# A change to a kernel

A Trainium2 kernel in raw Bass. Each change is traced through the code before it is run; then its result is given, and at the end why.

## The inputs

From the reference program:

~~~python
kernel_name = 'mk_flamingo_gated_d2_seqx_r8_74b1d4'
~~~

The reference program's inputs, by name, type and shape:

~~~text
x: float32 [4, 256, 256]
itok_BxS_13_99985: int32 [4, 256]
ctx_2048: float32 [4, 256, 256]
g_xattn: float32 [2]
g_ffn: float32 [2]
L0_ffn_w_gate: float32 [1024, 256]
L0_ffn_w_up: float32 [1024, 256]
L0_ffn_w_down: float32 [256, 1024]
L1_xattn_Wq: float32 [256, 2048]
L1_xattn_Wk: float32 [256, 2048]
L1_xattn_Wv: float32 [256, 2048]
L1_xattn_Wo: float32 [2048, 256]
L1_ffn_gate_w: float32 [32, 256]
L1_ffn_gate_bias: float32 [32]
L1_ffn_fc1_w: float32 [128, 256]
L1_ffn_fc2_w: float32 [256, 128]
L1_ffn_w1: float32 [32, 128, 128]
L1_ffn_w2: float32 [32, 128, 128]
L1_ffn_shared_up_w: float32 [512, 256]
L1_ffn_shared_down_w: float32 [256, 512]
~~~

## The kernel

This version passes the check below. Parts that the changes do not touch are left out, as marked.

~~~python
import concourse.bass as bass
from concourse import mybir
from contextlib import ExitStack
def flamingo_two_layer_kernel(nc, x, ids, ctx_t, g_xattn, g_ffn, w_gate_t, w_up_t, w_down_t,
                              w_blocks, gate_w_t, gate_bias, fc1_t, fc2_t, w1_t, w2_t,
                              shared_up_t, shared_down_t, ident_in, had_in, cw_scratch, k_scratch, v_scratch, out, batches):
    F32, F32R, BF16, I32 = mybir.dt.float32, mybir.dt.float32r, mybir.dt.bfloat16, mybir.dt.int32
    ALU, ACT, AX = mybir.AluOpType, mybir.ActivationFunctionType, mybir.AxisListType
    P = 128
    T, D = x.shape
    NB = batches
    S = T // NB
    NT = T // P
    DC = D // P
    NG = 2
    GN = NT // NG
    GT = T // NG
    GB = NB // NG
    INTER = w_gate_t.shape[1]
    IC = INTER // P
    NH = 4 * w_blocks.shape[1]
    NU = NG * NH
    E = gate_w_t.shape[1]
    NGRP, TOPG = 4, 2
    EG = E // NGRP
    SI = shared_up_t.shape[1]
    SC = SI // P
    LN_EPS, Q_EPS = 1e-5, 1e-5
    ROUTED_SCALE = 2.5
    TOK_PER_EXPERT = 12500 // NB
    ROUND = 12582912.0
    RSQRT_GUESS = float(0x5F3759DF - 2**31)
    QK_SCALE = float(P) ** -0.5
    W_COUNT = float(INTER * D)
    CW_LEAST = 1e-30
    ctx = ExitStack()
    with ctx:
        def sb(name, shape, dt=F32, where=None):
            return (where or ctx).enter_context(nc.sbuf_tensor(name, shape, dt))
        def sem(name):
            return ctx.enter_context(nc.semaphore(name))
# ... lines 42 to 45 left out
        cT_hi = sb("cT_hi", [P, DC, NB * S], F32R)
        cT_lo = sb("cT_lo", [P, DC, NB * S], F32R)
# ... lines 48 to 50 left out
        zeros = sb("zeros", [P, 512], F32R)
# ... lines 52 to 71 left out
        blk_raw = [sb(f"blk_raw{i}", [P, 4 * D], F32, early) for i in range(2)]
        kv_w_hi = [sb(f"kv_w_hi{i}", [P, 4 * D], F32R, early) for i in range(2)]
        kv_w_lo = [sb(f"kv_w_lo{i}", [P, 4 * D], F32R, early) for i in range(2)]
        kv_out = [sb(f"kv_out{i}", [P, 512], F32, early) for i in range(4)]
        wq_hi, wq_lo, wo_hi, wo_lo = [None] * 4, [None] * 4, [None] * 4, [None] * 4
        def head_weights(q, where):
            wq_hi[q] = sb(f"wq_hi{q}", [P, 4 * D], F32R, where)
            wq_lo[q] = sb(f"wq_lo{q}", [P, 4 * D], F32R, where)
            wo_hi[q] = sb(f"wo_hi{q}", [P, 4 * D], F32R, where)
            wo_lo[q] = sb(f"wo_lo{q}", [P, 4 * D], F32R, where)
        head_weights(1, early)
        region = ExitStack()
        cT_raw = sb("cT_raw", [P, DC, NB * S], F32, region)
# ... lines 85 to 153 left out
        before = sb("before", [P, NGRP, NGRP], F32, region)
# ... lines 155 to 186 left out
        e_hi = [sb(f"e_hi{i}", [P, T], F32R, part) for i in range(2)]
        e_lo = [sb(f"e_lo{i}", [P, T], F32R, part) for i in range(2)]
        yl = sb("yl", [P, T], F32, part)
        part.close()
        region.close()
        ps = ctx.enter_context(nc.psum_tensor("ps", [P, 8, 512], F32))
        ld_const, ld_had, ld_ids, ld_ctx, ld_gates = sem("ld_const"), sem("ld_had"), sem("ld_ids"), sem("ld_ctx"), sem("ld_gates")
        ld_x = [sem(f"ld_x{g}") for g in range(NG)]
        ld_w = [sem(f"ld_w{i}") for i in range(3)]
        ld_small = sem("ld_small")
        ld_blk = [sem(f"ld_blk{i}") for i in range(2)]
        ld_k = [sem(f"ld_k{i}") for i in range(2)]
        ld_v = [sem(f"ld_v{i}") for i in range(2)]
# ... lines 200 to 209 left out
        ctx_hi_done, ctx_done = sem("ctx_hi_done"), sem("ctx_done")
        a_filled, a_first_copied, a_taken = sem("a_filled"), sem("a_first_copied"), sem("a_taken")
# ... lines 212 to 218 left out
        fly_step, fly_done = sem("fly_step"), sem("fly_done")
        scales_ready = sem("scales_ready")
        fT_filled, fT_hi_done, fT_done = sem("fT_filled"), sem("fT_hi_done"), sem("fT_done")
        had_filled, s2_ready, q2_done, q2_clipped = sem("had_filled"), sem("s2_ready"), sem("q2_done"), sem("q2_clipped")
        q2T_filled, q2T_done, y1_filled, y1_taken = sem("q2T_filled"), sem("q2T_done"), sem("y1_filled"), sem("y1_taken")
        small_split = sem("small_split")
        blk_hi_done, blk_done = sem("blk_hi_done"), sem("blk_done")
        kv_filled, kv_taken = sem("kv_filled"), sem("kv_taken")
        k_hi_done, k_done, v_hi_done, v_done = sem("k_hi_done"), sem("k_done"), sem("v_hi_done"), sem("v_done")
        q_filled, q_hi_done, q_done = sem("q_filled"), sem("q_hi_done"), sem("q_done")
        s_filled, max_done, exp_done, rsum_done, probs_done = (
            sem("s_filled"), sem("max_done"), sem("exp_done"), sem("rsum_done"), sem("probs_done"))
        p_filled, p_hi_done, p_done = sem("p_filled"), sem("p_hi_done"), sem("p_done")
# ... lines 232 to 247 left out
        N_BANK = [0, 6]
        U_BANK = [4, 5, 0, 1]
        Y3_BANK = [6, 7, 3, 2]
        U_PAIR = [4, 6, 2]
        FRONT = [("N", 0), ("L", 0), ("X", 0), ("U", 0), ("N", 1), ("U", 1), ("U", 2), ("L", 1), ("U", 3),
                 ("B", 0), ("X", 1)] + [("U", n) for n in range(SC, NG * SC)]
        BLOCKS = [("K", 0), ("V", 0), ("Q", 0), ("O", 0), ("K", 1), ("V", 1), ("K", 2), ("Q", 1), ("V", 2), ("O", 1), ("Q", 2),
                  ("K", 3), ("O", 2), ("V", 3), ("Q", 3), ("V", 0), ("O", 3), ("K", 1), ("V", 1), ("K", 2), ("V", 2),
                  ("K", 3), ("V", 3)]
        STEP_OF_BLOCK = {0: 10, 1: 11, 2: 12, 3: 13, 4: 14, 5: 15, 6: 16, 7: 17, 9: 18, 11: 19, 13: 20, 15: 21, 17: 22}
        UNITS, SLOT, SLOT_ENDS = [], {}, {}
        for j, (kind, quad) in enumerate(BLOCKS):
            if kind in "KV":
                SLOT[j] = len(SLOT) % 2
                again = (kind, quad) in BLOCKS[:j]
                halves = [0, 1] if (kind, quad) == ("K", 0) else [1] if again else [0]
                UNITS += [(kind, quad, n, g, j) for g in halves for n in range(4)]
                SLOT_ENDS[j] = len(UNITS)
        NF = len(UNITS)
        FILLS = {"a11": 1, "y2": 1, "y6": 4, "g0": 2, "g1": 1, "f0": 6, "g2": 1, "f1": 2, "d4": 0, "d5": 1, "c6": 1, "d6": 2}
        FRONT_UNITS = sum(FILLS.values())
        for k in range(FRONT_UNITS, NF):
            FILLS["me"[(k - FRONT_UNITS) % 2] + str((k - FRONT_UNITS) // 2)] = 1
        FILL_AT = {}
        for key, n in FILLS.items():
            FILL_AT[key] = range(sum(map(len, FILL_AT.values())), sum(map(len, FILL_AT.values())) + n)
        def fills(key):
            return FILL_AT.get(key, ())
        def fill_bank(k):
            if k in FILL_AT["y2"] or k in FILL_AT["y6"]:
                return 4 + k % 2
            return k % 2 if k < FRONT_UNITS else 1 - (k - FRONT_UNITS) % 2
        def stored_by(u):
            g, quad = u // NH, u % NH // 4
            return max(k for k, (kind, q, n, half, j) in enumerate(UNITS)
                       if q == quad and half == g and (kind == "V" or n == u % 4))
        STAGES = [("G", 0), ("U", 0), ("H", 2), ("C", 3), ("F", 1), ("D", 3)]
        FFN = [("Q", 0)]
# ... lines 286 to 308 left out
        def block_parts(j):
            kind, quad = BLOCKS[j]
            if kind == "Q":
                return wq_hi[quad], wq_lo[quad]
            if kind == "O":
                return wo_hi[quad], wo_lo[quad]
            return kv_w_hi[SLOT[j]], kv_w_lo[SLOT[j]]
        @block.sync
        def _(sp):
            sp.dma_start(xr[:, 0:GN, :], x[0:GT, :].rearrange("(n p) d -> p n d", p=P)).then_inc(ld_x[0], 16)
            sp.dma_start(eye[:, :], ident_in).then_inc(ld_const, 16)
            sp.dma_start(cT_raw[:, :, :], ctx_t.rearrange("(c p) n -> p c n", p=P)).then_inc(ld_ctx, 16)
            sp.dma_start(xr[:, GN:NT, :], x[GT:T, :].rearrange("(n p) d -> p n d", p=P)).then_inc(ld_x[1], 16)
            sp.dma_start(ids_row[:, :], ids.rearrange("(a t) -> a t", a=1).broadcast_to([P, T])).then_inc(ld_ids, 16)
            sp.dma_start(ids_col[:, :], ids.rearrange("(n p) -> p n", p=P),
                         allow_slow_non_contiguous=True).then_inc(ld_ids, 16)
            sp.dma_start(gl[:, 0:2], g_xattn.rearrange("(a t) -> a t", a=1).broadcast_to([P, 2])).then_inc(ld_gates, 16)
            sp.dma_start(gl[:, 2:4], g_ffn.rearrange("(a t) -> a t", a=1).broadcast_to([P, 2])).then_inc(ld_gates, 16)
            for i, (w, c) in enumerate(((w_gate_t, DC), (w_up_t, DC), (w_down_t, IC))):
                sp.dma_start(wraw[i][:, :].rearrange("p (c n) -> p c n", c=c),
                             w.rearrange("(c p) n -> p c n", p=P)).then_inc(ld_w[i], 16)
            def load_block(j):
                kind, quad = BLOCKS[j]
                if j >= 2:
                    sp.wait_ge(blk_done, j - 1)
                sp.dma_start(blk_raw[j % 2][:, :], w_blocks["KVQO".index(kind), quad]).then_inc(ld_blk[j % 2], 16)
            load_block(0)
            load_block(1)
            sp.dma_start(had_raw[:, :, :], had_in).then_inc(ld_had, 16)
            sp.dma_start(fc1_raw[:, :, :], fc1_t.rearrange("(c p) n -> p c n", p=P)).then_inc(ld_small, 16)
            sp.dma_start(gw_raw[:, :, :], gate_w_t.rearrange("(c p) n -> p c n", p=P)).then_inc(ld_small, 16)
            sp.dma_start(fc2[:, :], fc2_t).then_inc(ld_small, 16)
            sp.dma_start(gbias[:, :], gate_bias.rearrange("(a t) -> a t", a=1).broadcast_to([P, E])).then_inc(ld_small, 16)
            def store(key):
                for k in fills(key):
                    kind, quad, n, g, j = UNITS[k]
                    sp.wait_ge(kv_taken, k + 1)
                    if kind == "K":
                        dst, src = k_scratch[g, 4 * quad + n], kv_out[k % 4][:, :]
                    else:
                        dst = v_scratch[g, 4 * quad:4 * quad + 4, :, n, :].rearrange("h p d -> p h d")
                        src = kv_out[k % 4][:, :].rearrange("p (h d) -> p h d", h=4)
                    sp.dma_start(dst, src).then_inc(kv_stored[k % 4], 16)
            def load_head(u, what):
                last = stored_by(u)
                for b in range(4):
                    sp.wait_ge(kv_stored[b], 16 * len(range(b, last + 1, 4)))
                raw, scratch, done, ld = (k_raw, k_scratch, k_done, ld_k) if what == "K" else (v_raw, v_scratch, v_done, ld_v)
                if u >= 2:
                    sp.wait_ge(done, u - 1)
                src = scratch[u // NH, u % NH]
                sp.dma_start(raw[u % 2][:, :], src if what == "K" else src.rearrange("p n d -> p (n d)")).then_inc(ld[u % 2], 16)
            store("a11")
            load_block(2)
            store("y2")
            load_block(3)
            store("y6")
            load_block(4)
            store("g0")
# ... lines 368 to 421 left out
        def _(pool):
            steps = [0]
            def own(ins):
                steps[0] += 1
                ins.then_inc(pool_step, 1)
                pool.wait_ge(pool_step, steps[0])
            nc.gpsimd.memset(ones[:, :], 1.0).then_inc(set_up, 1)
            nc.gpsimd.memset(zeros[:, :].bitcast(F32), 0.0).then_inc(set_up, 1)
            def high(dst, src):
                return nc.gpsimd.tensor_tensor(dst, src, zeros[:, 0:1].bitcast(F32).to_broadcast([P, src.shape[1]]), ALU.add)
            def block_low(j):
                pool.wait_ge(blk_hi_done, j + 1)
                hi, lo = block_parts(j)
                nc.gpsimd.tensor_tensor(lo[:, :], blk_raw[j % 2][:, :], hi[:, :].bitcast(F32), ALU.subtract).then_inc(blk_done, 1)
            def key_low(u):
                pool.wait_ge(k_hi_done, u + 1)
                nc.gpsimd.tensor_tensor(k_lo[u % 2][:, :], k_raw[u % 2][:, :], k_hi[u % 2][:, :].bitcast(F32),
                                        ALU.subtract).then_inc(k_done, 1)
            def value_low(u):
                pool.wait_ge(v_hi_done, u + 1)
                nc.gpsimd.tensor_tensor(v_lo[u % 2][:, :], v_raw[u % 2][:, :], v_hi[u % 2][:, :].bitcast(F32),
                                        ALU.subtract).then_inc(v_done, 1)
            pool.wait_ge(ld_ids, 32)
            for e in range(1, NB):
                nc.gpsimd.tensor_scalar(ge_row[:, e - 1, :], ids_row[:, :], float(e * TOK_PER_EXPERT), None, ALU.is_ge)\
                    .then_inc(masks_ready, 1)
            block_low(0)
            for i in range(3):
                if i == 2:
                    block_low(1)
                pool.wait_ge(wscale_done, 1)
                own(nc.gpsimd.tensor_scalar(wraw[i][:, :], wraw[i][:, :], wscale[:, i:i + 1], ROUND, ALU.mult, ALU.add))
                own(nc.gpsimd.tensor_scalar(wraw[i][:, :], wraw[i][:, :], ROUND + 1.0, ROUND - 1.0, ALU.min, ALU.max))
                nc.gpsimd.tensor_scalar(wq8[i][:, :], wraw[i][:, :], -ROUND, 1.0, ALU.add, ALU.mult).then_inc(w_ternary, 1)
            pool.wait_ge(ld_small, 64)
            nc.gpsimd.tensor_copy(gw_hi[:, :, :], gw_raw[:, :, :])
            own(nc.gpsimd.tensor_copy(fc1_hi[:, :, :], fc1_raw[:, :, :]))
            nc.gpsimd.tensor_tensor(gw_lo[:, :, :], gw_raw[:, :, :], gw_hi[:, :, :].bitcast(F32), ALU.subtract)
            nc.gpsimd.tensor_tensor(fc1_lo[:, :, :], fc1_raw[:, :, :], fc1_hi[:, :, :].bitcast(F32), ALU.subtract).then_inc(small_split, 1)
            pool.wait_ge(scales_ready, 1)
            block_low(2)
            block_low(3)
            for n in range(NT):
                pool.wait_ge(inner_done, n + 1)
                if n:
                    pool.wait_ge(fly_done, n)
                half = INTER // 2
                src = inner[:, n % 2, :]
                nc.gpsimd.tensor_tensor(fly[:, 0:half], src[:, 0:half], src[:, half:INTER], ALU.add)
                nc.gpsimd.tensor_tensor(fly[:, half:INTER], src[:, 0:half], src[:, half:INTER], ALU.subtract).then_inc(fly_step, 1)
                pool.wait_ge(fly_step, n + 1)
                f = fly[:, :].rearrange("p (a two c) -> p a two c", a=2, two=2)
                d = src.rearrange("p (a two c) -> p a two c", a=2, two=2)
                nc.gpsimd.tensor_tensor(d[:, :, 0], f[:, :, 0], f[:, :, 1], ALU.add)
                nc.gpsimd.tensor_tensor(d[:, :, 1], f[:, :, 0], f[:, :, 1], ALU.subtract).then_inc(fly_done, 1)
                if n < 2:
                    block_low(4 + n)
                elif n == 3:
                    block_low(6)
                elif n == 5:
                    key_low(0)
                elif n == 6:
                    value_low(0)
                elif n == 7:
                    key_low(1)
            pool.wait_ge(h_ready, NG + 1)
            block_low(7)
            block_low(8)
            block_low(9)
            def normalise(u, b):
                pool.wait_ge(rsum_done, GB * u + b + 1)
                nc.gpsimd.tensor_tensor(probs[:, b, :, :], probs[:, b, :, :],
                                        rsum[:, b, :].unsqueeze(2).to_broadcast([P, 2, S]), ALU.mult).then_inc(probs_done, 1)
            for u in range(NU):
# ... lines 496 to 501 left out
                if u in STEP_OF_BLOCK:
                    block_low(STEP_OF_BLOCK[u])
            pool.wait_ge(y2_filled, 4)
            nc.gpsimd.memset(before[:, :, :], 0.0).then_inc(set_up, 1)
            pool.wait_ge(set_up, 3)
            for a in range(1, NGRP):
                last = nc.gpsimd.memset(before[:, a, 0:a], 1.0)
# ... lines 509 to 514 left out
            def shared_lows(g):
                for n in range(g * SC, (g + 1) * SC):
                    s = slice(g * GT, (g + 1) * GT)
                    pool.wait_ge(su_taken, n + 1)
                    nc.gpsimd.tensor_tensor(s_lo[:, n % SC, s], s_sq[:, n % 2, :], s_hi[:, n % SC, s].bitcast(F32), ALU.subtract)\
                        .then_inc(s_done, 1)
            shared_lows(0)
            def split_w1(pair):
                b = pair % 2
                pool.wait_ge(ld_w1[b], 16 * (pair // 2 + 1))
                if pair >= 2:
                    pool.wait_ge(up_filled, 2 * pair - 2)
                own(high(w1_hi[b][:, :, :].rearrange("p e n -> p (e n)"), w1_raw[b][:, :, :].rearrange("p e n -> p (e n)")))
                nc.gpsimd.tensor_tensor(w1_lo[b][:, :, :], w1_raw[b][:, :, :], w1_hi[b][:, :, :].bitcast(F32),
                                        ALU.subtract).then_inc(w1_split, 1)
            def split_w2(pair):
                b = pair % 2
                pool.wait_ge(ld_w2[b], 16 * (pair // 2 + 1))
                if pair >= 2:
                    pool.wait_ge(down_done, 2 * pair - 2)
                own(high(w2_hi[b][:, :, :].rearrange("p e n -> p (e n)"), w2_raw[b][:, :, :].rearrange("p e n -> p (e n)")))
                nc.gpsimd.tensor_tensor(w2_lo[b][:, :, :], w2_raw[b][:, :, :], w2_hi[b][:, :, :].bitcast(F32),
                                        ALU.subtract).then_inc(w2_split, 1)
# ... lines 538 to 546 left out
        def _(act):
            def norm_hi(k, g, bank):
                act.wait_ge(hT_filled, k * NG + g + 1)
                nc.scalar.activation(hT_hi[:, :, g * GT:(g + 1) * GT], ps[:, bank:bank + 2, :], ACT.Copy).then_inc(hT_hi_done, 1)
            def block_high(j):
                act.wait_ge(ld_blk[j % 2], 16 * (j // 2 + 1))
                if j in SLOT:
                    earlier = [m for m in SLOT if m < j and SLOT[m] == SLOT[j]]
                    if earlier:
                        act.wait_ge(kv_filled, SLOT_ENDS[earlier[-1]])
                nc.scalar.activation(block_parts(j)[0][:, :], blk_raw[j % 2][:, :], ACT.Copy).then_inc(blk_hi_done, 1)
            def take(key):
                for k in fills(key):
                    act.wait_ge(kv_filled, k + 1)
                    if k >= 4:
                        act.wait_ge(kv_stored[k % 4], 16 * (k // 4))
                    nc.scalar.activation(kv_out[k % 4][:, :], ps[:, fill_bank(k), :], ACT.Copy).then_inc(kv_taken, 1)
            act.wait_ge(ld_ctx, 16)
            nc.scalar.activation(cT_hi[:, :, :], cT_raw[:, :, :], ACT.Copy).then_inc(ctx_hi_done, 1)
            norm_hi(0, 0, 6)
            def sum_weight(i):
                act.wait_ge(ld_w[i], 16)
                return nc.scalar.activation(wq8[i][:, :], wraw[i][:, :], ACT.Abs, accum_out=wsum[:, i:i + 1])
            def first_expert(g):
                act.wait_ge(a_filled, NB * g + 1)
                nc.scalar.activation(a_sel[:, g, :, :], ps[:, 2:4, :], ACT.Copy).then_inc(a_first_copied, 1)
            sum_weight(0)
            sum_weight(1)
            first_expert(0)
            act.wait_ge(ld_gates, 32)
            nc.scalar.activation(tg[:, :], gl[:, :], ACT.Tanh).then_inc(tanh_done, 1)
            block_high(0)
            norm_hi(0, 1, 6)
            sum_weight(2).then_inc(wsum_done, 1)
            act.wait_ge(ld_had, 16)
            nc.scalar.activation(had[:, :, :].rearrange("p a n -> p (a n)"), had_raw[:, :, :].rearrange("p a n -> p (a n)"), ACT.Copy)\
                .then_inc(had_copied, 1)
            for g in range(NG):
# ... lines 585 to 588 left out
                act.wait_ge(a_taken, (NB - 1) * (g + 1))
                nc.scalar.activation(a_silu[:, :, :], a_sel[:, g, :, :], ACT.Silu).then_inc(a_silu_done, 1)
                act.wait_ge(z_ready, g + 1)
                nc.scalar.activation(z_hi[:, g, :, :], a_sel[:, g, :, :], ACT.Copy).then_inc(z_hi_done, 1)
            take("y2")
            block_high(2)
            block_high(3)
            take("y6")
            def tokens_back(g):
                act.wait_ge(q1T_filled, g + 1)
                b = pair_of["Q", g]
                nc.scalar.activation(qT[:, g, :, :], ps[:, b:b + 2, :], ACT.Copy, bias=-ROUND).then_inc(q1T_done, 1)
            def key_high(u):
                act.wait_ge(ld_k[u % 2], 16 * (u // 2 + 1))
                nc.scalar.activation(k_hi[u % 2][:, :], k_raw[u % 2][:, :], ACT.Copy).then_inc(k_hi_done, 1)
            def value_high(u):
                act.wait_ge(ld_v[u % 2], 16 * (u // 2 + 1))
                nc.scalar.activation(v_hi[u % 2][:, :], v_raw[u % 2][:, :], ACT.Copy).then_inc(v_hi_done, 1)
            def query_high(u):
                act.wait_ge(q_filled, u + 1)
                nc.scalar.activation(qT_hi[u % 2][:, :], ps[:, Q_BANK[u == 1], :], ACT.Copy, scale=QK_SCALE).then_inc(q_hi_done, 1)
            tokens_back(0)
            for i in range(NT + 3):
                if i < NT:
                    act.wait_ge(gate_filled, i + 1)
                    b = pair_of["G", i]
                    nc.scalar.activation(inner[:, i % 2, :], ps[:, b:b + 2, :], ACT.Silu, scale=c_gate[:, i:i + 1])\
                        .then_inc(silu_done, 1)
                    take("g" + str(i))
                if i < 1:
                    block_high(4)
                if i == GN - 1:
                    tokens_back(1)
                if 0 <= i - 3 < NT:
                    act.wait_ge(q2T_filled, i - 2)
                    b = pair_of["C", i - 3]
                    nc.scalar.activation(q2T[:, :, :], ps[:, b:b + 2, :], ACT.Copy, bias=-ROUND).then_inc(q2T_done, 1)
                if 0 <= i - 1 < NT:
                    act.wait_ge(fT_filled, i)
                    b = pair_of["F", i - 1]
                    nc.scalar.activation(fT_hi[:, :, :], ps[:, b:b + 2, :], ACT.Copy).then_inc(fT_hi_done, 1)
                if i == 1:
                    take("f0")
                    block_high(5)
                if 0 <= i - 2 < NT:
                    act.wait_ge(s2_ready, i - 1)
                    b = pair_of["H", i - 2]
                    nc.scalar.activation(q2[:, :], ps[:, b:b + 2, :], ACT.Copy,
                                         scale=am2[:, i % 2, 2:3], bias=ROUND).then_inc(q2_done, 1)
                if i == 2:
                    take("f1")
                    block_high(6)
                elif i == 5:
                    key_high(0)
                elif i == 6:
                    value_high(0)
                elif i == 7:
                    key_high(1)
# ... lines 647 to 657 left out
            def exponent(u, b):
                act.wait_ge(max_done, GB * u + b + 1)
                for t in range(2):
                    last = nc.scalar.activation(probs[:, b, t, :], ps[:, S_BANK[b], t * S:(t + 1) * S], ACT.Exp,
                                                bias=nmax[:, b, t:t + 1], accum_out=esum[:, b, t:t + 1])
                last.then_inc(exp_done, 1)
            def probs_high(u, b):
                act.wait_ge(p_filled, GB * u + b + 1)
                nc.scalar.activation(pT_hi[:, b, :, :].rearrange("p k q -> p (k q)"), ps[:, P_BANK[b], :], ACT.Copy).then_inc(p_hi_done, 1)
            def output_high(u):
                act.wait_ge(o_filled, u + 1)
                nc.scalar.activation(oT_hi[u % 2][:, :], ps[:, O_BANK, :], ACT.Copy).then_inc(o_hi_done, 1)
# ... lines 670 to 723 left out
        def _(dve):
            steps = [0]
            V = nc.vector
            def own(ins):
                steps[0] += 1
                ins.then_inc(dve_step, 1)
                dve.wait_ge(dve_step, steps[0])
            def stats(n):
                return V.bn_stats(st[:, n, :], xr[:, n, :])
            def factors_begin(t0, t1):
                for n in range(t0, t1):
                    last = V.bn_aggr(mv[:, n, :], st[:, n, :])
                own(last)
                v, y = ln_v[:, t0:t1], ln_y[:, t0:t1]
                own(V.tensor_scalar(v, mv[:, t0:t1, 1], LN_EPS, None, ALU.add))
                own(V.tensor_scalar(ln_i[:, t0:t1], v.bitcast(I32), 1, None, ALU.logical_shift_right))
                own(V.tensor_scalar(y.bitcast(I32), ln_i[:, t0:t1], -1.0, RSQRT_GUESS, ALU.mult, ALU.add))
            def newton(t0, t1, count):
                v, y, t = ln_v[:, t0:t1], ln_y[:, t0:t1], ln_t[:, t0:t1]
                for _ in range(count):
                    own(V.scalar_tensor_tensor(t, y, 0.5, y, ALU.mult, ALU.mult))
                    own(V.tensor_tensor(t, t, v, ALU.mult))
                    own(V.scalar_tensor_tensor(y, t, 1.5, y, ALU.subtract, ALU.mult))
            def factors(t0, t1):
                factors_begin(t0, t1)
                newton(t0, t1, 3)
            def scaled(g):
                for n in range(g * GN, (g + 1) * GN):
                    last = V.tensor_scalar(h[:, n, :], xr[:, n, :], mv[:, n, 0:1], ln_y[:, n:n + 1], ALU.subtract, ALU.mult)
                return last
            def norm(g, counted=0):
                for n in range(g * GN + counted, (g + 1) * GN):
                    last = stats(n)
                own(last)
                factors(g * GN, (g + 1) * GN)
                return scaled(g)
            def norm_lo(k, g, bank):
                dve.wait_ge(hT_hi_done, k * NG + g + 1)
                s = slice(g * GT, (g + 1) * GT)
                V.tensor_tensor(hT_lo[:, :, s], ps[:, bank:bank + 2, :], hT_hi[:, :, s].bitcast(F32), ALU.subtract).then_inc(hT_done, 1)
            dve.wait_ge(ld_x[0], 16)
            norm(0).then_inc(h_ready, 1)
            dve.wait_ge(ctx_hi_done, 1)
            V.tensor_tensor(cT_lo[:, :, :], cT_raw[:, :, :], cT_hi[:, :, :].bitcast(F32), ALU.subtract).then_inc(ctx_done, 1)
            norm_lo(0, 0, 6)
            dve.wait_ge(ld_x[1], 16)
            norm(1).then_inc(h_ready, 1)
            dve.wait_ge(ld_ids, 32)
            for e in range(1, NB):
                last = V.tensor_scalar(ge_col[:, e - 1, :], ids_col[:, :], float(e * TOK_PER_EXPERT), None, ALU.is_ge)
# ... lines 774 to 778 left out
            def gates_and_means():
                dve.wait_ge(tanh_done, 1)
                own(V.tensor_scalar(tgm[:, :, :], tgm[:, :, :], tg[:, 0:1], None, ALU.mult))
                dve.wait_ge(wtot_filled, 1)
                own(V.tensor_scalar(wmean[:, :], ps[:, 7, 0:3], 1.0 / W_COUNT, Q_EPS, ALU.mult, ALU.max))
                V.tensor_scalar(fdown[:, :], wmean[:, 2:3], tg[:, 2:3], 1.0 / 128.0, ALU.mult, ALU.mult)
                V.reciprocal(wscale[:, :], wmean[:, :]).then_inc(wscale_done, 1)
# ... lines 786 to 840 left out
            def query_low(u):
                dve.wait_ge(q_hi_done, u + 1)
                V.scalar_tensor_tensor(qT_lo[u % 2][:, :], ps[:, Q_BANK[u == 1], :], QK_SCALE, qT_hi[u % 2][:, :].bitcast(F32),
                                       ALU.mult, ALU.subtract).then_inc(q_done, 1)
            def probs_low(u, b):
                dve.wait_ge(p_hi_done, GB * u + b + 1)
                V.tensor_tensor(pT_lo[:, b, :, :].rearrange("p k q -> p (k q)"), ps[:, P_BANK[b], :],
                                pT_hi[:, b, :, :].rearrange("p k q -> p (k q)").bitcast(F32), ALU.subtract).then_inc(p_done, 1)
            def output_low(u):
                dve.wait_ge(o_hi_done, u + 1)
                V.tensor_tensor(oT_lo[u % 2][:, :], ps[:, O_BANK, :], oT_hi[u % 2][:, :].bitcast(F32), ALU.subtract).then_inc(o_done, 1)
            def take_max(u, b):
                dve.wait_ge(s_filled, GB * u + b + 1)
                V.tensor_reduce(nmax[:, b, :], ps[:, S_BANK[b], :].rearrange("p (t k) -> p t k", t=2), AX.X, ALU.max,
                                negate=True).then_inc(max_done, 1)
            def invert_sum(u, b):
                dve.wait_ge(exp_done, GB * u + b + 1)
                V.reciprocal(rsum[:, b, :], esum[:, b, :]).then_inc(rsum_done, 1)
            def add_attention(g):
                for n in range(g * GN, (g + 1) * GN):
                    dve.wait_ge(y2_filled, n // 2 + 1)
                    V.scalar_tensor_tensor(xr[:, n, :], ps[:, Y_BANK[n % GN // 2], (n % 2) * D:(n % 2 + 1) * D], tg[:, 1:2],
                                           xr[:, n, :], ALU.mult, ALU.add).then_inc(y2_taken, 1)
                    if n % GN:
                        dve.wait_ge(y2_taken, n)
                        stats(n - 1)
                dve.wait_ge(y2_taken, (g + 1) * GN)
                return stats((g + 1) * GN - 1)
# ... lines 869 to 950 left out
            def split_latent(g):
                dve.wait_ge(xl_hi_done, g + 1)
                V.tensor_tensor(xl_lo[:, g * GT:(g + 1) * GT], ps[:, 3, :], xl_hi[:, g * GT:(g + 1) * GT].bitcast(F32),
                                ALU.subtract).then_inc(xl_done, 1)
# ... lines 955 to 1012 left out
            def root(e):
                u = U_PAIR[e % 3]
                dve.wait_ge(up_filled, e + 1)
                dve.wait_ge(ld_cw[e % 4], 16 * (e // 4 + 1))
                if e >= 2:
                    dve.wait_ge(e_sq_done, e - 1)
                V.scalar_tensor_tensor(e_r[e % 2][:, :], ps[:, u:u + 2, :].rearrange("p b t -> p (b t)"), 0.0, cw_row[e % 4][:, :],
                                       ALU.max, ALU.mult).then_inc(root_done, 1)
            def low(e):
                u = U_PAIR[e % 3]
                dve.wait_ge(e_hi_done, e + 1)
                dve.wait_ge(e_sq_done, e + 1)
                if e >= 2:
                    dve.wait_ge(down_done, e - 1)
                V.tensor_tensor(e_lo[e % 2][:, :], ps[:, u:u + 2, :].rearrange("p b t -> p (b t)"), e_hi[e % 2][:, :].bitcast(F32),
                                ALU.subtract).then_inc(e_lo_done, 1)
# ... lines 1029 to 1039 left out
        def _(pe):
            mm = nc.tensor.matmul
            def product(dst, lhs, rhs, first=True, last=True, check=True):
                (l_hi, l_lo), (r_hi, r_lo) = lhs, rhs
                kw = {} if check else {"skip_group_check": True}
                mm(dst, l_lo, r_hi, start=first, stop=False, **kw)
                mm(dst, l_hi, r_lo, start=False, stop=False, **kw)
                return mm(dst, l_hi, r_hi, start=False, stop=last, **kw)
            def both(hi, lo, *at):
                return hi[at], lo[at]
            A = slice(None)
            def transpose_norm(k, g, bank):
                pe.wait_ge(h_ready, k * NG + g + 1)
                for c in range(DC):
                    for j in range(GN):
                        last = nc.tensor.transpose(ps[:, bank + c, j * P:(j + 1) * P], h[:, g * GN + j, c * P:(c + 1) * P], ident)
                last.then_inc(hT_filled, 1)
            def fill_units(key):
                for k in fills(key):
                    kind, quad, n, g, j = UNITS[k]
                    u = int(key[1:])
                    pe.wait_ge(blk_done, j + 1)
                    if k >= FRONT_UNITS:
                        if key[0] == "e":
                            pe.wait_ge(q_done, u + 3)
                        elif u == 0:
                            pe.wait_ge(q_done, 2)
                        elif u == 1:
                            pe.wait_ge(kv_taken, FILL_AT["m0"][0] + 1)
                        else:
                            pe.wait_ge(o_done, u - 1)
                    elif k >= 2:
                        pe.wait_ge(kv_taken, k - 1)
                    elif key == "y2":
                        pe.wait_ge(a_taken, (NB - 1) * NG)
                    if key == "g0":
                        pe.wait_ge(y0_taken, NT)
                    elif key == "d5":
                        wait_freed(last_user[0])
                    w, tokens = both(kv_w_hi[SLOT[j]], kv_w_lo[SLOT[j]], A, A), both(cT_hi, cT_lo, A)
                    for c in range(DC):
                        if kind == "K":
                            at = slice((n * DC + c) * P, (n * DC + c + 1) * P)
                            lhs, rhs = both(*w, A, at), both(*tokens, A, c, slice(g * GT, (g + 1) * GT))
                        else:
                            t = g * GN + n
                            lhs, rhs = both(*tokens, A, c, slice(t * P, (t + 1) * P)), both(*w, A, slice(c * 512, (c + 1) * 512))
                        last = product(ps[:, fill_bank(k), :], lhs, rhs, c == 0, c == DC - 1)
                    last.then_inc(kv_filled, 1)
            def query(u):
                g, quad, n = u // NH, u % NH // 4, u % 4
                pe.wait_ge(hT_done, NG + g + 1)
                pe.wait_ge(blk_done, BLOCKS.index(("Q", quad)) + 1)
                if u < 2:
                    pe.wait_ge(kv_taken, FRONT_UNITS)
                elif fills("e" + str(u - 3)):
                    pe.wait_ge(kv_taken, fills("e" + str(u - 3))[-1] + 1)
                else:
                    pe.wait_ge(q_done, u if u > 2 else 1)
                for c in range(DC):
                    at = slice((n * DC + c) * P, (n * DC + c + 1) * P)
# ... lines 1101 to 1103 left out
            def scores(u, b):
                pe.wait_ge(q_done, u + 1)
                pe.wait_ge(k_done, u + 1)
                if u:
                    pe.wait_ge(exp_done, GB * (u - 1) + b + 1)
                else:
                    wait_freed(last_user[2])
                for t in range(2):
                    at = slice(b * S + t * P, b * S + (t + 1) * P)
                    last = product(ps[:, S_BANK[b], t * S:(t + 1) * S], both(qT_hi[u % 2], qT_lo[u % 2], A, at),
                                   both(k_hi[u % 2], k_lo[u % 2], A, slice(b * S, (b + 1) * S)))
                last.then_inc(s_filled, 1)
            def probs_back(u, b):
                pe.wait_ge(probs_done, GB * u + b + 1)
                if u:
                    pe.wait_ge(p_done, GB * (u - 1) + b + 1)
                else:
                    wait_freed(last_user[4])
                for k in range(2):
                    for t in range(2):
                        last = nc.tensor.transpose(ps[:, P_BANK[b], k * S + t * P:k * S + (t + 1) * P],
                                                   probs[:, b, t, k * P:(k + 1) * P], ident)
                last.then_inc(p_filled, 1)
# ... lines 1127 to 1161 left out
            def wait_freed(user):
                done = user[1] + 1
                if user[0] == "N":
                    done += NG
                pe.wait_ge(freed[user[0]], done)
# ... lines 1167 to 1221 left out
                else:
                    pe.wait_ge(q2T_done, n + 1)
                    pe.wait_ge(w_ternary, 3)
                    for c in range(IC):
                        last = mm(ps[:, pair_of["C", n], 0:D], q2T[:, c, :], w_down[:, c, :], start=(c == 0), stop=(c == IC - 1))
                    last.then_inc(y1_filled, 1)
            pe.wait_ge(ld_const, 16)
            transpose_norm(0, 0, 6)
            pe.wait_ge(ctx_done, 1)
            for g in range(NG):
                pe.wait_ge(hT_done, g + 1)
                for e in range(NB):
                    if e >= 2 or g:
                        before_e = (e - 2) % NB
                        before_g = g if e >= 2 else g - 1
# ... lines 1237 to 1353 left out
            def up(e):
                pe.wait_ge(w1_split, e // 2 + 1)
                if e >= 3:
                    pe.wait_ge(e_lo_done, e - 2)
                w = both(w1_hi[e // 2 % 2], w1_lo[e // 2 % 2], A, e % 2, A)
                for t in range(2):
                    last = product(ps[:, U_PAIR[e % 3] + t, :], w, both(xl_hi, xl_lo, A, slice(t * GT, (t + 1) * GT)))
                last.then_inc(up_filled, 1)
            def down(e):
                pe.wait_ge(w2_split, e // 2 + 1)
                pe.wait_ge(e_lo_done, e + 1)
                w = both(w2_hi[e // 2 % 2], w2_lo[e // 2 % 2], A, e % 2, A)
                for t in range(2):
                    last = product(ps[:, t, :], w, both(e_hi[e % 2], e_lo[e % 2], A, slice(t * GT, (t + 1) * GT)),
                                   False, e == E - 1, check=False)
                last.then_inc(down_done, 1)
# ... lines 1370 to 1384 left out
def kernel(**inputs):
# ... lines 1386 to 1389 left out
    B, S, D = a["x"].shape
    T, P = B * S, 128
    heads = a["L1_xattn_Wq"].shape[1] // P
    def by_head(w):
        return w.reshape(D // P, P, heads // 4, 4, P).transpose(2, 1, 3, 0, 4).reshape(heads // 4, P, 4 * D)
# ... lines 1395 to 1423 left out
    args = [nc.dram_tensor(k, v.shape, mybir.dt.from_np(v.dtype), kind="ExternalInput").ap() for k, v in arrays.items()]
    experts = a["L1_ffn_gate_w"].shape[0]
    scratch = nc.dram_tensor("cw_scratch", (experts, T), mybir.dt.float32, kind="Internal").ap()
    k_scratch = nc.dram_tensor("k_scratch", (2, heads, P, T // 2), mybir.dt.float32, kind="Internal").ap()
    v_scratch = nc.dram_tensor("v_scratch", (2, heads, P, T // 2 // P, P), mybir.dt.float32, kind="Internal").ap()
    out = nc.dram_tensor("out", (T, D), mybir.dt.float32, kind="ExternalOutput").ap()
# ... lines 1430 to 1433 left out
~~~

## The check

Each version is built for the chip and then run in the instruction-level simulator with its race detector on. The run must end, and the outputs must be finite and agree with the reference within bounds. A version can fail by a data race, a semaphore race, a deadlock, NaN or inf, wrong values, a read of memory that it has not written, or a refusal by the build. The simulator fills memory that was never written with NaN and refuses most reads of bytes that still belong to an earlier tile.

## Change 1, to the kernel above

~~~diff
--- before.py
+++ after.py
@@ -190,7 +190,8 @@
         part.close()
         region.close()
         ps = ctx.enter_context(nc.psum_tensor("ps", [P, 8, 512], F32))
-        ld_const, ld_had, ld_ids, ld_ctx, ld_gates = sem("ld_const"), sem("ld_had"), sem("ld_ids"), sem("ld_ctx"), sem("ld_gates")
+        ld_const, ld_had, ld_ids, ld_gates = sem("ld_const"), sem("ld_had"), sem("ld_ids"), sem("ld_gates")
+        ld_ctx = [sem(f"ld_ctx{g}") for g in range(NG)]
         ld_x = [sem(f"ld_x{g}") for g in range(NG)]
         ld_w = [sem(f"ld_w{i}") for i in range(3)]
         ld_small = sem("ld_small")
@@ -222,7 +223,7 @@
         had_filled, s2_ready, q2_done, q2_clipped = sem("had_filled"), sem("s2_ready"), sem("q2_done"), sem("q2_clipped")
         q2T_filled, q2T_done, y1_filled, y1_taken = sem("q2T_filled"), sem("q2T_done"), sem("y1_filled"), sem("y1_taken")
         small_split = sem("small_split")
-        blk_hi_done, blk_done = sem("blk_hi_done"), sem("blk_done")
+        blk_hi_done, blk_done, first_keys_done = sem("blk_hi_done"), sem("blk_done"), sem("first_keys_done")
         kv_filled, kv_taken = sem("kv_filled"), sem("kv_taken")
         k_hi_done, k_done, v_hi_done, v_done = sem("k_hi_done"), sem("k_done"), sem("v_hi_done"), sem("v_done")
         q_filled, q_hi_done, q_done = sem("q_filled"), sem("q_hi_done"), sem("q_done")
@@ -251,10 +252,10 @@
         U_PAIR = [4, 6, 2]
         FRONT = [("N", 0), ("L", 0), ("X", 0), ("U", 0), ("N", 1), ("U", 1), ("U", 2), ("L", 1), ("U", 3),
                  ("B", 0), ("X", 1)] + [("U", n) for n in range(SC, NG * SC)]
-        BLOCKS = [("K", 0), ("V", 0), ("Q", 0), ("O", 0), ("K", 1), ("V", 1), ("K", 2), ("Q", 1), ("V", 2), ("O", 1), ("Q", 2),
-                  ("K", 3), ("O", 2), ("V", 3), ("Q", 3), ("V", 0), ("O", 3), ("K", 1), ("V", 1), ("K", 2), ("V", 2),
+        BLOCKS = [("K", 0), ("V", 0), ("K", 1), ("V", 1), ("K", 2), ("Q", 0), ("V", 2), ("O", 0), ("K", 3), ("Q", 1), ("V", 3),
+                  ("O", 1), ("V", 0), ("Q", 2), ("K", 1), ("O", 2), ("V", 1), ("Q", 3), ("K", 2), ("V", 2), ("O", 3),
                   ("K", 3), ("V", 3)]
-        STEP_OF_BLOCK = {0: 10, 1: 11, 2: 12, 3: 13, 4: 14, 5: 15, 6: 16, 7: 17, 9: 18, 11: 19, 13: 20, 15: 21, 17: 22}
+        STEP_OF_BLOCK = {0: 10, 1: 11, 2: 12, 3: 13, 4: 14, 5: 15, 6: 16, 7: 17, 8: 18, 10: 19, 11: 20, 12: 21, 14: 22}
         UNITS, SLOT, SLOT_ENDS = [], {}, {}
         for j, (kind, quad) in enumerate(BLOCKS):
             if kind in "KV":
@@ -264,7 +265,8 @@
                 UNITS += [(kind, quad, n, g, j) for g in halves for n in range(4)]
                 SLOT_ENDS[j] = len(UNITS)
         NF = len(UNITS)
-        FILLS = {"a11": 1, "y2": 1, "y6": 4, "g0": 2, "g1": 1, "f0": 6, "g2": 1, "f1": 2, "d4": 0, "d5": 1, "c6": 1, "d6": 2}
+        FILLS = {"s0": 4, "s1": 2, "a11": 1, "y2": 1, "y6": 4, "g0": 2, "g1": 2, "f0": 4, "g2": 1, "f1": 3, "d4": 0, "d5": 1,
+                 "c6": 1, "d6": 2}
         FRONT_UNITS = sum(FILLS.values())
         for k in range(FRONT_UNITS, NF):
             FILLS["me"[(k - FRONT_UNITS) % 2] + str((k - FRONT_UNITS) // 2)] = 1
@@ -315,9 +317,19 @@
             return kv_w_hi[SLOT[j]], kv_w_lo[SLOT[j]]
         @block.sync
         def _(sp):
+            def load_block(j):
+                kind, quad = BLOCKS[j]
+                if j >= 2:
+                    sp.wait_ge(blk_done, j - 1)
+                sp.dma_start(blk_raw[j % 2][:, :], w_blocks["KVQO".index(kind), quad]).then_inc(ld_blk[j % 2], 16)
+            def load_context(g):
+                s = slice(g * GT, (g + 1) * GT)
+                sp.dma_start(cT_raw[:, :, s], ctx_t[:, s].rearrange("(c p) n -> p c n", p=P)).then_inc(ld_ctx[g], 16)
+            load_context(0)
+            load_block(0)
             sp.dma_start(xr[:, 0:GN, :], x[0:GT, :].rearrange("(n p) d -> p n d", p=P)).then_inc(ld_x[0], 16)
+            load_context(1)
             sp.dma_start(eye[:, :], ident_in).then_inc(ld_const, 16)
-            sp.dma_start(cT_raw[:, :, :], ctx_t.rearrange("(c p) n -> p c n", p=P)).then_inc(ld_ctx, 16)
             sp.dma_start(xr[:, GN:NT, :], x[GT:T, :].rearrange("(n p) d -> p n d", p=P)).then_inc(ld_x[1], 16)
             sp.dma_start(ids_row[:, :], ids.rearrange("(a t) -> a t", a=1).broadcast_to([P, T])).then_inc(ld_ids, 16)
             sp.dma_start(ids_col[:, :], ids.rearrange("(n p) -> p n", p=P),
@@ -327,12 +339,6 @@
             for i, (w, c) in enumerate(((w_gate_t, DC), (w_up_t, DC), (w_down_t, IC))):
                 sp.dma_start(wraw[i][:, :].rearrange("p (c n) -> p c n", c=c),
                              w.rearrange("(c p) n -> p c n", p=P)).then_inc(ld_w[i], 16)
-            def load_block(j):
-                kind, quad = BLOCKS[j]
-                if j >= 2:
-                    sp.wait_ge(blk_done, j - 1)
-                sp.dma_start(blk_raw[j % 2][:, :], w_blocks["KVQO".index(kind), quad]).then_inc(ld_blk[j % 2], 16)
-            load_block(0)
             load_block(1)
             sp.dma_start(had_raw[:, :, :], had_in).then_inc(ld_had, 16)
             sp.dma_start(fc1_raw[:, :, :], fc1_t.rearrange("(c p) n -> p c n", p=P)).then_inc(ld_small, 16)
@@ -358,6 +364,8 @@
                     sp.wait_ge(done, u - 1)
                 src = scratch[u // NH, u % NH]
                 sp.dma_start(raw[u % 2][:, :], src if what == "K" else src.rearrange("p n d -> p (n d)")).then_inc(ld[u % 2], 16)
+            store("s0")
+            store("s1")
             store("a11")
             load_block(2)
             store("y2")
@@ -441,11 +449,17 @@
                 pool.wait_ge(v_hi_done, u + 1)
                 nc.gpsimd.tensor_tensor(v_lo[u % 2][:, :], v_raw[u % 2][:, :], v_hi[u % 2][:, :].bitcast(F32),
                                         ALU.subtract).then_inc(v_done, 1)
+            pool.wait_ge(blk_hi_done, 1)
+            for n in range(4):
+                s = slice(n * D, (n + 1) * D)
+                last = nc.gpsimd.tensor_tensor(kv_w_lo[0][:, s], blk_raw[0][:, s], kv_w_hi[0][:, s].bitcast(F32), ALU.subtract)
+                last.then_inc(first_keys_done, 1)
+            pool.wait_ge(first_keys_done, 4)
+            nc.gpsimd.memset(zeros[:, 0:1].bitcast(F32), 0.0).then_inc(blk_done, 1)
             pool.wait_ge(ld_ids, 32)
             for e in range(1, NB):
                 nc.gpsimd.tensor_scalar(ge_row[:, e - 1, :], ids_row[:, :], float(e * TOK_PER_EXPERT), None, ALU.is_ge)\
                     .then_inc(masks_ready, 1)
-            block_low(0)
             for i in range(3):
                 if i == 2:
                     block_low(1)
@@ -474,9 +488,11 @@
                 d = src.rearrange("p (a two c) -> p a two c", a=2, two=2)
                 nc.gpsimd.tensor_tensor(d[:, :, 0], f[:, :, 0], f[:, :, 1], ALU.add)
                 nc.gpsimd.tensor_tensor(d[:, :, 1], f[:, :, 0], f[:, :, 1], ALU.subtract).then_inc(fly_done, 1)
-                if n < 2:
-                    block_low(4 + n)
+                if n == 1:
+                    block_low(4)
                 elif n == 3:
+                    block_low(5)
+                elif n == 4:
                     block_low(6)
                 elif n == 5:
                     key_low(0)
@@ -561,9 +577,15 @@
                     if k >= 4:
                         act.wait_ge(kv_stored[k % 4], 16 * (k // 4))
                     nc.scalar.activation(kv_out[k % 4][:, :], ps[:, fill_bank(k), :], ACT.Copy).then_inc(kv_taken, 1)
-            act.wait_ge(ld_ctx, 16)
-            nc.scalar.activation(cT_hi[:, :, :], cT_raw[:, :, :], ACT.Copy).then_inc(ctx_hi_done, 1)
+            for g in range(NG):
+                s = slice(g * GT, (g + 1) * GT)
+                act.wait_ge(ld_ctx[g], 16)
+                nc.scalar.activation(cT_hi[:, :, s], cT_raw[:, :, s], ACT.Copy).then_inc(ctx_hi_done, 1)
+                if g == 0:
+                    block_high(0)
+            take("s0")
             norm_hi(0, 0, 6)
+            take("s1")
             def sum_weight(i):
                 act.wait_ge(ld_w[i], 16)
                 return nc.scalar.activation(wq8[i][:, :], wraw[i][:, :], ACT.Abs, accum_out=wsum[:, i:i + 1])
@@ -575,7 +597,6 @@
             first_expert(0)
             act.wait_ge(ld_gates, 32)
             nc.scalar.activation(tg[:, :], gl[:, :], ACT.Tanh).then_inc(tanh_done, 1)
-            block_high(0)
             norm_hi(0, 1, 6)
             sum_weight(2).then_inc(wsum_done, 1)
             act.wait_ge(ld_had, 16)
@@ -592,8 +613,8 @@
                 nc.scalar.activation(z_hi[:, g, :, :], a_sel[:, g, :, :], ACT.Copy).then_inc(z_hi_done, 1)
             take("y2")
             block_high(2)
+            take("y6")
             block_high(3)
-            take("y6")
             def tokens_back(g):
                 act.wait_ge(q1T_filled, g + 1)
                 b = pair_of["Q", g]
@@ -615,7 +636,7 @@
                     nc.scalar.activation(inner[:, i % 2, :], ps[:, b:b + 2, :], ACT.Silu, scale=c_gate[:, i:i + 1])\
                         .then_inc(silu_done, 1)
                     take("g" + str(i))
-                if i < 1:
+                if i == 1:
                     block_high(4)
                 if i == GN - 1:
                     tokens_back(1)
@@ -629,6 +650,7 @@
                     nc.scalar.activation(fT_hi[:, :, :], ps[:, b:b + 2, :], ACT.Copy).then_inc(fT_hi_done, 1)
                 if i == 1:
                     take("f0")
+                elif i == 3:
                     block_high(5)
                 if 0 <= i - 2 < NT:
                     act.wait_ge(s2_ready, i - 1)
@@ -637,6 +659,7 @@
                                          scale=am2[:, i % 2, 2:3], bias=ROUND).then_inc(q2_done, 1)
                 if i == 2:
                     take("f1")
+                elif i == 4:
                     block_high(6)
                 elif i == 5:
                     key_high(0)
@@ -761,10 +784,14 @@
                 dve.wait_ge(hT_hi_done, k * NG + g + 1)
                 s = slice(g * GT, (g + 1) * GT)
                 V.tensor_tensor(hT_lo[:, :, s], ps[:, bank:bank + 2, :], hT_hi[:, :, s].bitcast(F32), ALU.subtract).then_inc(hT_done, 1)
+            def context_low(g):
+                s = slice(g * GT, (g + 1) * GT)
+                dve.wait_ge(ctx_hi_done, g + 1)
+                V.tensor_tensor(cT_lo[:, :, s], cT_raw[:, :, s], cT_hi[:, :, s].bitcast(F32), ALU.subtract).then_inc(ctx_done, 1)
+            context_low(0)
             dve.wait_ge(ld_x[0], 16)
             norm(0).then_inc(h_ready, 1)
-            dve.wait_ge(ctx_hi_done, 1)
-            V.tensor_tensor(cT_lo[:, :, :], cT_raw[:, :, :], cT_hi[:, :, :].bitcast(F32), ALU.subtract).then_inc(ctx_done, 1)
+            context_low(1)
             norm_lo(0, 0, 6)
             dve.wait_ge(ld_x[1], 16)
             norm(1).then_inc(h_ready, 1)
@@ -1058,7 +1085,13 @@
                 for k in fills(key):
                     kind, quad, n, g, j = UNITS[k]
                     u = int(key[1:])
-                    pe.wait_ge(blk_done, j + 1)
+                    if key == "s0":
+                        pe.wait_ge(first_keys_done, n + 1)
+                        pe.wait_ge(ctx_done, 1)
+                    else:
+                        pe.wait_ge(blk_done, j + 1)
+                    if key == "s1":
+                        pe.wait_ge(ctx_done, 2)
                     if k >= FRONT_UNITS:
                         if key[0] == "e":
                             pe.wait_ge(q_done, u + 3)
@@ -1070,7 +1103,7 @@
                             pe.wait_ge(o_done, u - 1)
                     elif k >= 2:
                         pe.wait_ge(kv_taken, k - 1)
-                    elif key == "y2":
+                    if key == "y2":
                         pe.wait_ge(a_taken, (NB - 1) * NG)
                     if key == "g0":
                         pe.wait_ge(y0_taken, NT)
@@ -1225,9 +1258,10 @@
                     for c in range(IC):
                         last = mm(ps[:, pair_of["C", n], 0:D], q2T[:, c, :], w_down[:, c, :], start=(c == 0), stop=(c == IC - 1))
                     last.then_inc(y1_filled, 1)
+            fill_units("s0")
             pe.wait_ge(ld_const, 16)
             transpose_norm(0, 0, 6)
-            pe.wait_ge(ctx_done, 1)
+            fill_units("s1")
             for g in range(NG):
                 pe.wait_ge(hT_done, g + 1)
                 for e in range(NB):
~~~

### Trace

1. Hunks in order.
 - `ld_ctx` becomes two semaphores, and `first_keys_done` is added.
 - `BLOCKS` and `STEP_OF_BLOCK` are reordered. `FILLS` gains `s0` (4) and `s1` (2), and `g1`, `f0`, `f1` change.
 - SP loads `cT_raw` in halves, loads block 0 early, and stores `s0` and `s1` first.
 - Pool splits the low part of block 0 into four, then counts `blk_done` with a memset of `zeros[:, 0:1]`. Lows 4 to 6 move to n = 1, 3, 4.
 - ACT copies the context in halves and runs `block_high(0)` between them. It takes `s0` and `s1` early, and `block_high` 3 to 6 move.
 - DVE gets `context_low(g)`.
 - PE gets new waits in `fill_units`, and runs `s0` and `s1` around the first transposes.

2. Sizes and unit table. The two-bank copies and S = 2P give D = 256, T = 1024, GT = 512, NB = 4, and the block list has four quads. The K/V order without Q and O is the same before and after: K0 V0 K1 V1 K2 V2 K3 V3 V0 K1 V1 K2 V2 K3 V3. UNITS therefore keeps its 64 entries: K0 is 0-7 (0-3 for g=0, 4-7 for g=1), V0 8-11, K1 12-15, V1 16-19, K2 20-23, V2 24-27, K3 28-31, V3 32-35. FILLS sums to 28, where it was 22. Keys: s0 0-3, s1 4-5, a11 6, y2 7, y6 8-11, g0 12-13, g1 14-15, f0 16-19, g2 20, f1 21-23, d5 24, c6 25, d6 26-27, then m0 = 28, e0 = 29, up to e17 = 63. The growth of 6 is even, so bank parity at a11, y2, d5 and c6 is unchanged.

3. Is unit 0 fed before PE reads it? SP sends context half 0 and block 0 on `ld_ctx[0]` and `ld_blk[0]`. ACT waits for each and writes `cT_hi` half 0 and `kv_w_hi[0]`. DVE `context_low(0)` waits `ctx_hi_done` 1. Pool waits `blk_hi_done` 1 and writes `kv_w_lo[0]` in slices of D = 256. PE unit n reads columns (2n+c)·128, which is [256n, 256n+256), after `first_keys_done` n+1 and `ctx_done` 1. Slices match and `kv_w_hi` is covered transitively. Units 4 and 5 read columns 512-1023 after `ctx_done` 2.

4. Can `first_keys_done` or `blk_done` rise out of order? The Trainium skill says Pool cores may run ahead of each other, but each core does its share in order and an instruction completes when all eight have finished. Slice n+1 thus cannot complete before slice n. `blk_done` 1 comes from the memset after `pool.wait_ge(first_keys_done, 4)`, so `load_block(2)`, which waits `blk_done` 1, cannot overwrite `blk_raw[0]` under a reader.

5. Does the memset into `zeros` disturb anyone? It rewrites 0.0 over 0.0. On Pool, `pool.wait_ge(first_keys_done, 4)` orders the memset after the earlier one, and the waits in `own` order the later `high` after it. Another engine reading that column before `blk_done` 1 would race; no such reader is printed, and PE passes `blk_done` 1 in `s1`, before the expert loop.

6. Starting handshakes. PE: s0, transposes, s1. ACT: context 0, block 0, context 1, take s0, norm_hi, take s1. Unit 2 (bank 0) waits `kv_taken` 1, unit 3 waits 2, unit 4 waits 3, unit 5 waits 4. Take of unit 4 needs `kv_stored[0]` ≥ 16; SP has no wait before `store("s0")`. norm_hi needs the transposes, which need `norm(0)` on DVE, behind only `context_low(0)`. No cycle.

7. Banks. s0, s1 and a11 use banks 0, 1, 0, 1, 0, 1, 0, and transposes use 6 and 7. Unit 7 goes to bank 5 with `a_taken` 6 waited, now under a plain `if`; that matters because k = 7 also satisfies `k >= 2`. Units 8-11 use banks 4, 5, 4, 5. Unit 9 waits `kv_taken` 8, which covers unit 7. g0 waits `y0_taken` 8 before reusing bank 0.

8. Does whatever next uses bank 0 after a11 wait for unit 6 rather than a literal count of 1? That wait is in left-out lines, as are waits after y6 and f1. The printed waits of this kind use `FILL_AT` or `FRONT_UNITS`; the hidden ones cannot be judged.

9. Weight slots: j0→0, j1→1, j2→0, j3→1, j4→0, j6→1, j8→0, j10→1. Ends: 8, 12, 16, 20, 24, 28, 32, 36.
 - `block_high(2)` needs `kv_filled` 8, and stands after take y2 (unit 7).
 - `block_high(3)` needs 12, and now stands after take y6. In its former place it would have stopped ACT ahead of the takes that let PE finish unit 11, so the move matters.
 - `block_high(4)` needs 16, after take g1.
 - `block_high(6)` needs 20, after f0.

10. Pool and SP against these. Low 4 at n=1 needs high 4 at ACT i=1, and g2 (unit 20) waits `blk_done` 5. Low 5 at n=3 needs high 5 at i=3. Low 6 at n=4 needs high 6 at i=4. Each Pool n needs only inner n from step n, so none waits on a later ACT step.
 SP's middle is left out. The earlier version took unit 14 inside f0 only after unit 10 was stored, also f0, and did `block_high(5)` after that take. So `store("f0")` must precede `load_block(7)`, the first load that now waits for block 5. Take f0 needs units 12-15 stored, and f1 needs 17-19. Loads 5 and 6 wait only on blocks 3 and 4, both available by i=1. No cycle appears.

11. Attention trips. Block 10 at u=0 serves units 32-35 (m2 to e3). Block 12 at u=2 needs `kv_filled` 32 (e1). Block 14 at u=4 needs 36 (e3). Block 16 at u=6 needs 40 (e5), 18 at u=8 needs 44 (e7), 19 at u=10 needs 48 (e9), 21 at u=12 needs 52, 22 at u=14 needs 56 (e13). Each serves from the second following step: block 22 feeds units 60-63 at m16. Q2 is ready at u=3, Q3 at u=7, O3 at u=11, before heads 8, 12 and 12.

12. Head loads. `stored_by` gives 11 for u=0-3, 19 for 4-7, 35 for 12-15 (e3), 39 for 16-19 (e5), 63 for 28-31 (e17). Every one is now stored earlier than before. `query(20)` follows e17; `query(21)` takes the `q_done` branch.

13. Operand forms are unchanged: F32R slices in SBUF, no Pool access to PSUM, DMA slices legal. `blk_raw`, `kv_out` and `kv_w_*` are used earlier in time, but they come from `early`, which is still open when `region` takes `cT_raw`, so those do not overlap.

14. Weighing. Every printed handshake closes. The riskiest new access is PE reading `kv_w_lo[0]` while Pool is still writing later slices; `pe.wait_ge(first_keys_done, n + 1)` closes it. The remaining risk is a hidden literal `kv_taken` count for banks 0, 1, 4 or 5, which would show as a data race. A pass is the forecast.

Verdict before the run: it passes the check (chance of passing: 77 in 100).

### Result

The version passed the check.

## Why change 1 passed

A near version failed with a data race:

~~~text
PsumBankConflict: PSUM bank conflict (core 0): PE WRITE(ps) and the earlier DVE READ(ps) both use PSUM bank 5, partitions 0-31, and nothing orders them: the earlier instruction is DVE instruction #77 and engine PE is only synchronized with DVE instructions through #75.
Prior Instruction I-2597 : DVE CopyPredicated out=[dt.float32@a_sel_set+1536:[[2048, 128], [1, 512]]] in=[dt.int32@ge_row_set+2560:[[3072, 128], [1, 512]], dt.float32@ps_set+2560:[[4096, 128], [1, 512]]]  update:S[a_taken]++1
[cut]
~~~

From that version to this one:

~~~diff
--- before.py
+++ after.py
@@ -1104,5 +1104,5 @@
                     elif k >= 2:
                         pe.wait_ge(kv_taken, k - 1)
-                    elif key == "y2":
+                    if key == "y2":
                         pe.wait_ge(a_taken, (NB - 1) * NG)
                     if key == "g0":
~~~

The place most exposed is unit 7, key `y2`. `fill_bank(7)` is `4 + 7 % 2`, bank 5, which DVE's predicated expert copies read and release through `a_taken`.

Before the change the `y2` unit was k = 1, so the chain fell past `elif k >= 2` to `elif key == "y2"`. The six new front units make it k = 7. Left as `elif`, that branch would be dead: only `pe.wait_ge(kv_taken, 6)` would run, and ACT's takes say nothing about DVE's reads. The plain `if key == "y2":` keeps `pe.wait_ge(a_taken, (NB - 1) * NG)`, a count of 6.

The near version differs in that line alone. Its message names bank 5, a DVE `CopyPredicated` that updates `a_taken`, and PE synchronised only through DVE #75 while the reader is #77. The PE instruction is cut off, so unit 7's matmul is the likely writer.

The rule is in the message and in the Trainium skill's PSUM page: two engines on one bank and quadrant must be ordered. On a chip, overlap raises `PSUM_COLLISION` and colliding reads mostly return wrong data (not run).

The trace in hindsight. The forecast was right. Step 7 decided it: it saw that "k = 7 also satisfies `k >= 2`" and that the plain `if` matters. The recount agrees: `FILLS` sums to 28 against 22, `y2` is unit 7 on bank 5, and the `a_taken` target is 6.

Step 14 ranked the `kv_w_lo[0]` slices as riskiest; the near run tests the bank 5 wait instead. Step 8 left hidden `kv_taken` waits open, step 5 hidden readers of `zeros`, and step 10 inferred the order of a store and `load_block(7)`. Step 11 also leans on left-out attention code. The pass settles these doubts for the simulator only.

To carry over. When units are added at the front of a numbered list, re-evaluate each `if`/`elif` chain that mixes an index test with a key test. A shifted index can make a bank's release wait unreachable.
